# A change to a kernel

A Trainium2 kernel in raw Bass. Each change is traced through the code before it is run; then its result is given, and at the end why.

## The kernel

This version passes the check below. Parts that the changes do not touch are left out, as marked.

~~~python
from contextlib import ExitStack
import concourse.bass as bass
from concourse import mybir
F32 = mybir.dt.float32
I32 = mybir.dt.int32
U32 = mybir.dt.uint32
F16 = mybir.dt.float16
ALU = mybir.AluOpType
ACT = mybir.ActivationFunctionType
AX_X = mybir.AxisListType.X
P = 128
EPS = 1e-5
NODE_BLOCK = 125
RUN = 5
WINDOWS = 125
HOT_WINDOWS = 4
STEPS = 25
FIRST_GROUP = 2
HIDDEN = 24
# ... lines 20 to 25 stand in the diff
    H = U_i.shape[1]
    DH = D // P
    HH = H // P
    CHUNKS = N // STEPS
    NB = NODE_BLOCK
    BLOCKS = N // NB
# ... lines 32 to 47 left out
    X_CHUNK = 5
# ... lines 49 to 53 left out
    NORMS = [(0, 5), (5, 10), (10, 15), (15, 25)]
    B_LOW = 32
    CONSTS, LATER = 4, 6
    assert OUTS * HOT_WINDOWS == P and BLOCKS == NORMS[-1][1]
# ... lines 58 to 64 left out
    with ExitStack() as ctx:
        def sb(name, shape, dt=F32):
            return ctx.enter_context(nc.sbuf_tensor(name, shape, dt))
        def ps(name, shape, dt=F32):
            return ctx.enter_context(nc.psum_tensor(name, shape, dt))
        def sem(name):
            return ctx.enter_context(nc.semaphore(name))
# ... lines 72 to 84 left out
        dst_rows = early(EDGE_ROWS, EDGE_COLS, I32)
# ... lines 86 to 94 left out
        before = early(EDGE_ROWS, -(-ROW_PARTS * NW // 2), F16)[:, 0:ROW_PARTS * NW].rearrange("p (q w) -> p q w", q=ROW_PARTS)
        row_f = early(WIN_ROWS, WIN_BATCHES)
        row_i = early(WIN_ROWS, WIN_BATCHES, I32)
        in_row = early(WIN_ROWS, WIN_BATCHES)
        start_f = early(WIN_ROWS, WIN_BATCHES)
        start_i = early(WIN_ROWS, WIN_BATCHES, I32)
        win_edges = early(WIN_ROWS, WIN_BATCHES * WIN_EDGES * 2, I32).rearrange(
            "p (b e a) -> p b e a", b=WIN_BATCHES, a=2)
        row_thr = early(P, NW)
        win_rows = early(WIN_ROWS, WIN_BATCHES * ROW_LEN, I32).rearrange("p (b e) -> p b e", b=WIN_BATCHES)
# ... lines 105 to 116 left out
        LATE_KEYS = (3, 5)
        late_n = (LATE_KEYS[1] - LATE_KEYS[0]) * WIN_EDGES
        late_win = before_c[0:WIN_ROWS, 0:2 * late_n].bitcast(I32).rearrange("p (b e a) -> p b e a", a=2, e=WIN_EDGES)
# ... lines 120 to 129 left out
        g_dst = general(EDGE_COLS, I32)
        g_src = general(EDGE_COLS, I32)
# ... lines 132 to 134 left out
        g_src_now = general(2, I32)
# ... lines 136 to 145 left out
        iota = sb("iota", [P, P, 2], F16)
        covered = sb("covered", [P, 1])
        open_f = sb("open_f", [1, 1])
        open_i = sb("open_i", [1, 1], I32)
        ones = sb("ones", [P, 1])
# ... lines 151 to 154 left out
        minus_half = sb("minus_half", [P, 1])
# ... lines 156 to 162 left out
        w_exp = sb("w_exp", [P, 3], I32)
        w_scale = sb("w_scale", [P, 3])
        w_unscale = sb("w_unscale", [P, 3])
        w_half = sb("w_half", [P, 2])
        h16 = sb("h16", [P, 2, HH, CHUNKS], F16)
        gb = sb("gb", [P, 3, HH])
        gx_scale = sb("gx_scale", [P, 1])
        stats = sb("stats", [NB, BLOCKS, 6])
# ... lines 171 to 177 stand in the diff
        TB = 2
        z2T = sb("z2T", [P, 2, 2, DH, TB, NB], F16)
        n_half = COLS[0][1]
        gate = sb("gate", [P, 2, MT, n_half])
        ig = sb("ig", [P, 2, HH, n_half])
# ... lines 183 to 191 left out
        far_i = sb("far_i", [1, 1], I32)
        bank = [ps(f"bank{i}", [P, 512]) for i in range(8)]
        ps_count = [bank[2], bank[3], bank[4]]
        ps_sum = [bank[0], bank[1]]
        EARLY_SUMS = 8
        def sum_bank(turn):
            return bank[7] if turn == 0 else ps_sum[turn % 2]
        ps_zT = bank[5]
        ps_early = bank[7]
        ps_g = [bank[0], bank[1]]
        ps_x = [bank[2], bank[3]]
        ps_out = [bank[4], bank[6], bank[7]]
        ps_one = bank[5]
        KEY_ROUNDS = [(0, 1), (1, 3), LATE_KEYS]
        def edges_of(n):
            b0, b1 = KEY_ROUNDS[n]
            if KEY_ROUNDS[n] == LATE_KEYS:
# ... lines 209 to 217 left out
        def edges_at(a, b):
            slot = a if b == 0 else 2 * ((b - 1) % 2) + a
            return bank[7][:, slot * P:(slot + 1) * P]
# ... lines 221 to 229 left out
        table_set = sem("table_set")
# ... lines 231 to 244 left out
        keys_ready = sem("keys_ready")
# ... lines 246 to 254 left out
        w_hi = sem("w_hi")
        w_split = sem("w_split")
        b_hi = sem("b_hi")
        b_split = sem("b_split")
        uv_hi = sem("uv_hi")
# ... lines 260 to 266 stand in the diff
        stats_ready = sem("stats_ready")
        newton_seq = sem("newton_seq")
        aggregated = sem("aggregated")
        z_ready = sem("z_ready")
        zT_ps = sem("zT_ps")
        zT_hi = sem("zT_hi")
        zT_ready = sem("zT_ready")
        line_ps = sem("line_ps")
# ... lines 275 to 368 left out
        OUT_ALL = [(step, d) for step in range(STEPS) for d in range(HH)]
        PRODUCTS = [(0, 0), (1, 0), (0, 1)]
        SUM_AFTER = 4
        assert FULL == HIDDEN
        FINISH_AT, NORM_AT, TURN_AT, HIGH_AT, LOW_AT = 36, 55, 53, 54, 63
# ... lines 374 to 380 stand in the diff
            last = LAST_AT[place]
            if w in last:
                return BLOCKS - len(last) + last.index(w)
            if place != FINISH_AT:
                for b, later in enumerate(FIRST_LATER):
# ... lines 386 to 388 left out
            first = 0 if place == FINISH_AT else len(FIRST_LATER)
# ... lines 390 to 404 left out
        def gates_at(w, out=False):
            last = LAST_GATES_OUT if out else LAST_GATES
            def place(b, j1, u):
                if b in last:
                    return last[b][u]
                at = FIRST_GATES + FIRST_GATES_STEP * u if b == 0 else (j1 - 1) * BLOCKS + GATES_AT + GATES_STEP * u
                return at + (1 if out else 0)
            return [(b, (j0, j1), u) for b, (j0, j1) in enumerate(BATCHES) for u in range(UNITS)
                    if w == place(b, j1, u)]
# ... lines 414 to 416 left out
        LATE_O = bank[3]
# ... lines 418 to 449 left out
        def low_by_dve(t):
            return t >= BLOCKS - 4
        def lows_dve(t):
            return sum(low_by_dve(u) for u in range(t + 1))
        def lows_act(t):
# ... lines 455 to 461 stand in the diff
        assert len(HOTS_OF) == BLOCKS and sum(HOTS_OF) == OUTS
        def first_hots(j):
            return range(sum(HOTS_OF[:max(0, min(j, BLOCKS))]), sum(HOTS_OF[:max(0, min(j + 1, BLOCKS))]))
        def first_counts(j):
            return first_hots(j - HOTS_LATER)
# ... lines 467 to 471 left out
        def gates_bank(unit):
            return bank[4] if unit >= PAIRS * UNITS and unit < len(BATCHES) * UNITS and unit % 2 == 0 else bank[6]
# ... lines 474 to 497 left out
        def _(sp):
# ... lines 499 to 504 left out
            def load_x(c):
                js = slice(c * X_CHUNK, (c + 1) * X_CHUNK)
                for p0, p1 in SPLIT:
                    sp.dma_start(x_sb[p0:p1, js, :], x_steps[p0:p1, js, :]).then_inc(x_in[c], 16)
# ... lines 509 to 532 left out
            def store_out(t0, t1, done):
                for p0, p1 in SPLIT:
                    sp.dma_start(out_steps[p0:p1, t0:t1, :], x_sb[p0:p1, t0:t1, :]).then_inc(done, 16)
# ... lines 536 to 559 left out
        def _(pool):
            later = list(range(FIRST_GROUP, GROUPS_S))
            n_later = len(later)
            nc.gpsimd.iota(row_thr[:, 0:n_later * CHUNKS], pattern=[[RUN, n_later], [STEPS, CHUNKS]],
                           base=RUN * FIRST_GROUP, channel_multiplier=0,
                           allow_small_or_imprecise_dtypes=True).then_inc(iotas, 1)
            nc.gpsimd.iota(row_thr[:, n_later * CHUNKS:NW], pattern=[[RUN, GROUPS_S - n_later], [STEPS, CHUNKS]],
                           base=0, channel_multiplier=0, allow_small_or_imprecise_dtypes=True).then_inc(iotas, 1)
            nc.gpsimd.iota(col_thr[:, 0:n_later], pattern=[[RUN, n_later]], base=RUN * FIRST_GROUP,
                           channel_multiplier=STEPS, allow_small_or_imprecise_dtypes=True).then_inc(iotas, 1)
            nc.gpsimd.iota(col_thr[:, n_later:GROUPS_S], pattern=[[RUN, GROUPS_S - n_later]], base=0,
# ... lines 571 to 573 left out
            nc.gpsimd.memset(ones[:, :], 1.0).then_inc(consts, 1)
            nc.gpsimd.memset(ident[:, :], 0.0).then_inc(ident_zero, 1)
            pool.wait_ge(ident_zero, 1)
            nc.gpsimd.affine_select(out=ident[:, :], in_=ident[:, :], compare_op=ALU.not_equal, fill=1.0, base=0,
                                    pattern=[[-1, P]], channel_multiplier=1).then_inc(consts, 1)
# ... lines 579 to 584 stand in the diff
            nc.gpsimd.memset(edges_p[96:P, :], -1.0).then_inc(later_set, 1)
            pool.wait_ge(later_set, 1)
            nc.gpsimd.memset(ones16[:, :], 0.0).then_inc(ones_zero, 1)
            pool.wait_ge(ones_zero, 1)
            nc.gpsimd.memset(ones16[0:1, :], 1.0).then_inc(later_set, 1)
            nc.gpsimd.memset(ones16[B_LOW:B_LOW + 1, :], 1.0).then_inc(later_set, 1)
            pool.wait_ge(later_set, 3)
            nc.gpsimd.tensor_scalar(minus_one[:, :], ident[0:NB, 0:NB], -1.0, None, ALU.mult).then_inc(later_set, 1)
# ... lines 593 to 603 stand in the diff
                    to.rearrange("p e a -> p (e a)"), None, dst_src,
                    bass.IndirectOffsetOnAxis(ap=start_i[:, b:b + 1].bitcast(U32), axis=0),
                ).then_inc(win_edges_in[b], 16)
            nc.gpsimd.memset(counts[0][:, :, :, NB:P], 0.0).then_inc(later_set, 1)
            nc.gpsimd.memset(line[:, :, 2 * D:LINE], 1.0).then_inc(later_set, 1)
            pool.wait_ge(later_set, LATER)
            def first_norm(j):
                pool.wait_ge(rstd_ready, 1 + [j < j1 for j0, j1 in NORMS].index(True))
# ... lines 612 to 629 stand in the diff
                    roots[0] += 1
                    ins.then_inc(root_seq, 1)
                    pool.wait_ge(root_seq, roots[0])
                pool.wait_ge(variance_ready, turn + 1)
                link(nc.gpsimd.tensor_tensor(y, v, minus_half[0:NB, 0:1], ALU.pow))
                link(nc.gpsimd.tensor_scalar(t, y, v, y, ALU.mult, ALU.mult))
                link(nc.gpsimd.tensor_scalar(t, t, -0.5, 1.5, ALU.mult, ALU.add))
                nc.gpsimd.tensor_tensor(y, y, t, ALU.mult).then_inc(root_ready, 1)
            def early_old_part(t):
                if t == 1:
                    pool.wait_ge(e_start, 2)
                elif t >= SHARP:
                    pool.wait_ge(e_h, t - SHARP + 1)
# ... lines 643 to 653 stand in the diff
                    early_old_part(turn)
                root(turn, ORDER[turn])
            early_old_part(HIDDEN)
            def low_part(q, h, seen):
                c0, c1 = COLS[q]
# ... lines 659 to 662 left out
            def old_part(q, h, c):
                c0, c1 = COLS[q]
                nc.gpsimd.tensor_tensor(hc[:, q, :, 0:c1 - c0], h[:, :, c0:c1], c_st[:, c, :, c0:c1], ALU.mult
# ... lines 666 to 696 left out
            def run_round(done, starts):
# ... lines 698 to 704 left out
                low_part(0, h_start[:, :, :], done + starts)
                for r in range(RUN):
                    step(done + (starts + r), h_states[:, r - 1, :, :] if r else h_start[:, :, :],
                         h_states[:, r, :, :], r if r else C_START)
                with pool.Fori(1, GROUPS_S) as s:
                    for r in range(RUN):
                        step(s * RUN + (done + (starts + r)), h_step(s * RUN + (r - 1)), h_step(s * RUN + r), r)
            where_far(pool, general_blocks, run_round, None)
        @block.scalar
        def _(act):
            act.dma_start(w_sb[:, 0:DH * D].rearrange("p (d h) -> p d h", d=DH),
# ... lines 716 to 726 stand in the diff
                    act.wait_ge(zT_ps, j - 3)
                nc.scalar.activation(z[:, j % 4, :], x_sb[:, j, :], ACT.Identity, bias=shift[:, j:j + 1],
                                     scale=rstd[:, j:j + 1]).then_inc(z_ready, 1)
            def copy_keys(n):
                act.wait_ge(edges_ps, n + 1)
                for b in range(*KEY_ROUNDS[n]):
                    slot = 0 if b == 0 else 2 * ((b - 1) % 2)
                    nc.scalar.activation(
                        kp[:, b * OUTS:(b + 1) * OUTS, :, :].rearrange("p k a g -> p a k g"),
                        bank[7][:, slot * P:(slot + 2) * P].rearrange("p (a k g) -> p a k g", a=2, g=HOT_WINDOWS),
                        ACT.Copy).then_inc(keys_ready, 1)
            def line_high(t):
                act.wait_ge(line_ps, t + 1)
                nc.scalar.activation(line[:, t, D:2 * D], bank[t % 2][0:NB, 0:D], ACT.Copy).then_inc(line_hi, 1)
            def line_low(t):
                act.wait_ge(line_left, lows_act(t))
                nc.scalar.activation(line[:, t, 0:D], bank[t % 2][0:NB, 0:D], ACT.Copy).then_inc(line_low_act, 1)
# ... lines 744 to 754 left out
                n0, n = i - last, last + 1
                nc.scalar.activation(counts[g % 2][:, :, :, n0:n0 + n],
                                     ps_count[group % 3][0:NB, 0:n * KEYS].rearrange(
                                         "p (n r t) -> p r t n", n=n, r=RUN),
                                     ACT.Copy).then_inc(counted, 1)
# ... lines 760 to 780 stand in the diff
                    act.wait_ge(zT_ps, j + 1)
                    if j >= 3:
                        act.wait_ge(line_ps, j - 2)
                    nc.scalar.activation(zT[:, j % 3, 0, :, :],
                                         bank[5 + j % 2][:, 0:DH * NB].rearrange("p (d n) -> p d n", d=DH),
                                         ACT.Copy).then_inc(zT_hi, 1)
                if j in TURN_KEYS:
                    copy_keys(TURN_KEYS.index(j))
# ... lines 789 to 795 left out
            def gates_out(at, n):
                nonlocal tile
                if tile == 0:
                    act.wait_ge(gx_scales_ready, 4)
                    act.reg_load(gx_factor, gx_scale[0:1, 0:1].bitcast(I32))
# ... lines 801 to 823 left out
            def early_gate(t, m0, m1):
                act.wait_ge(e_ps, 2 * t - (1 if m0 == 0 else 0))
                if m0 > 0 and t >= SHARP:
                    act.wait_ge(e_h, t - SHARP + 1)
                nc.scalar.activation(gate_w[:, m0:m1, :],
                                     early_bank(t, m0)[:, 0:(m1 - m0) * CHUNKS].rearrange("p (m k) -> p m k", k=CHUNKS),
                                     ACT.Tanh, scale=gate_scale).then_inc(e_gate, 1)
# ... lines 831 to 837 stand in the diff
            for w in range(PLACES_END):
                if w + WINDOWS < NW:
                    counts_out(w + WINDOWS)
                if w == TURN_LATE_KEYS:
                    copy_keys(len(TURN_KEYS))
# ... lines 843 to 849 stand in the diff
                    n, u, w_from, w16 = uv_parts[UV_HIGH.index(w)]
                    nc.scalar.activation(w16[:, 0, :, n * H:(n + 1) * H], w_from[:, :, n, :], ACT.Copy,
                                         scale=uv_scale(n, u)).then_inc(uv_hi, 1)
                t = early_turn(w, E_SEED)
                if t:
# ... lines 855 to 868 left out
                for _, (j0, j1), u in gates_at(w, out=True):
                    gates_out(j0, j1 - j0)
# ... lines 871 to 890 left out
            def gate_ig(q, turn):
# ... lines 892 to 894 left out
                nc.scalar.activation(gate[:, q, 0:2 * HH, 0:n],
                                     ps_g[q][:, 0:2 * HH * n].rearrange("p (m k) -> p m k", k=n), ACT.Tanh,
                                     scale=gate_scale).then_inc(ig_gate[q], 1)
            def gate_o(q, turn):
# ... lines 899 to 901 left out
                nc.scalar.activation(gate[:, q, 2 * HH:MT, 0:n],
                                     ps_x[q][:, 0:HH * n].rearrange("p (m k) -> p m k", k=n), ACT.Tanh,
                                     scale=gate_scale).then_inc(o_gate[q], 1)
            def cell_tanh(q, turn, c, c0, c1):
                act.wait_ge(c_ready[q], turn)
                nc.scalar.activation(tc[:, q, :, 0:c1 - c0], c_st[:, c, :, c0:c1], ACT.Tanh,
# ... lines 908 to 945 left out
            def run_round(done, starts):
# ... lines 947 to 958 left out
                for q in range(2):
                    seed(q, first, done + 1)
                gates(0, 1, done + 1)
                for i in range(1, RUN * FIRST_GROUP):
                    turn = done + (1 + i)
# ... lines 964 to 967 left out
                with act.Fori(FIRST_GROUP, GROUPS_S) as s:
                    for r in range(RUN):
                        turn = s * RUN + (done + (1 + r))
                        seed(0, s * RUN + (r - RUN * FIRST_GROUP), turn)
                        gates(1, r, s * RUN + (done + r))
                        seed(1, s * RUN + (r - RUN * FIRST_GROUP), turn)
                        gates(0, (r + 1) % RUN, turn)
                gates(1, 0, done + STEPS)
            where_far(act, general_blocks, run_round, None)
        @block.tensor
        def _(pe):
            pe.wait_ge(col_set, 1)
            for k in range(ROW_PARTS):
                pe.wait_ge(before_ready, k + 1)
                for b in range(WIN_BATCHES):
                    mm = nc.tensor.matmul(bank[7][0:WIN_ROWS, b:b + 1], before[:, k, b * WIN_ROWS:(b + 1) * WIN_ROWS],
# ... lines 984 to 992 stand in the diff
                for n in range(n0, n1):
                    mm = nc.tensor.transpose(to[0:1, (n - n0) * P:(n - n0 + 1) * P], w_max[:, n:n + 1], ident[:, :])
                mm.then_inc(w_max_turned, 1)
            def spread_tops(n0, n1, to, times):
                pe.wait_ge(w_max_one, times)
                nc.tensor.matmul(to[:, 2 * P:2 * P + n1 - n0], ones_row[:, :], w_one[:, n0:n1], start=True, stop=True
# ... lines 999 to 1001 left out
            turn_tops(0, 1, bank[4], 1)
            keep_busy(WARM_TOPS)
            spread_tops(0, 1, bank[4], 1)
            keep_busy(WARM_FIRST)
            def turn_keys(n):
                b0, b1 = KEY_ROUNDS[n]
                pe.wait_ge(edges_placed, n + 1)
                if n:
                    pe.wait_ge(keys_ready, b0)
                if KEY_ROUNDS[n] == LATE_KEYS:
# ... lines 1012 to 1025 left out
                                 start=True, stop=True).then_inc(count_ps, 1)
            def sums(turn, s):
                of = counts[turn // RUN % 2][:, turn % RUN, s, :]
                nc.tensor.matmul(sum_bank(turn)[:, 0:D + 1], of, line[:, s, D:2 * D + 1],
                                 start=(s == 0), stop=False, skip_group_check=True)
                return nc.tensor.matmul(sum_bank(turn)[:, 0:D], of, line[:, s, 0:D],
# ... lines 1032 to 1043 stand in the diff
                    mm.then_inc(zT_ps, 1)
                for k in first_counts(j):
                    for w in range(windows_of(k), windows_of(k + 1)):
# ... lines 1047 to 1052 stand in the diff
                        pe.wait_ge(w_split, 1)
                        pe.wait_ge(b_split, 1)
                    if t >= 2 and low_by_dve(t - 2):
                        pe.wait_ge(line_low_dve, lows_dve(t - 2))
                    elif t >= 2:
                        pe.wait_ge(line_low_act, lows_act(t - 2))
                    nc.tensor.matmul(bank[t % 2][0:NB, 0:D], ones16[:, :], b16[:, :], start=True, stop=False)
                    parts = [(d, w_part, z_part) for w_part, z_part in PRODUCTS for d in range(DH)]
                    for n, (d, w_part, z_part) in enumerate(parts):
                        mm = nc.tensor.matmul(bank[t % 2][0:NB, 0:D], zT[:, t % 3, z_part, d, :],
                                              W16[:, w_part, d, :], start=False, stop=(n == len(parts) - 1))
                    mm.then_inc(line_ps, 1)
                t = j - 3
                if t >= 0 and not low_by_dve(t):
                    pe.wait_ge(line_hi, t + 1)
# ... lines 1068 to 1073 stand in the diff
                if j == BLOCKS + 2:
                    pe.wait_ge(counted, OUTS)
                    pe.wait_ge(keys_ready, KEY_ROUNDS[len(TURN_KEYS) - 1][1])
                    pe.wait_ge(later_set, LATER)
                    pe.wait_ge(line_low_act, lows_act(EARLY_SUMS - 1))
# ... lines 1079 to 1129 left out
            def early_product(to, m0, m1, v_part, h_part):
                for m in range(m0, m1):
                    for d in range(HH):
                        mm = nc.tensor.matmul(to[:, (m - m0) * CHUNKS:(m - m0 + 1) * CHUNKS],
# ... lines 1134 to 1139 left out
            def set_bits(have=()):
                for q, (c0, c1) in enumerate(COLS):
                    for to, m in ((ps_g[q], 2 * HH), (ps_x[q], HH)):
                        if any(to is b for b in have):
                            continue
                        mm = nc.tensor.matmul(to[:, 0:m * (c1 - c0)], V16[:, 0, 0, 0:P],
                                              V16[:, 0, 0, 0:m * (c1 - c0)], start=True, stop=True)
                mm.then_inc(bits_set, 1)
            for w in range(PLACES_END):
# ... lines 1149 to 1154 left out
                if w == TURN_LATE_KEYS:
                    turn_keys(len(TURN_KEYS))
                if w == 108:
                    pe.wait_ge(keys_ready, WIN_BATCHES)
# ... lines 1159 to 1176 left out
                for b, (j0, j1), u in gates_at(w):
                    gates_x(j1 - j0, b % 2, j1)
# ... lines 1179 to 1193 left out
                t = block_at(w, TURN_AT)
# ... lines 1195 to 1197 left out
            nc.tensor.matmul(ps_one[0:1, 0:1], covered[:, :], ones[:, 0:1], start=True, stop=True
                             ).then_inc(covered_ps, 1)
            def multiply(q, m0, m1, to, part, last):
# ... lines 1201 to 1203 left out
                for m in range(m0, m1):
                    for d in range(HH):
                        mm = nc.tensor.matmul(
                            to[:, m % (2 * HH) * n:(m % (2 * HH) + 1) * n], V16[:, v_part, d, m * P:(m + 1) * P],
# ... lines 1208 to 1238 left out
            for t in range(HIDDEN + 1, DONE + 1):
                n = t - HIDDEN
                for q in range(2):
                    full_products(q, n, n - 1, n)
                    for step, d in out_parts(t, q):
                        if (step, d) == (STEPS - 1, 1):
                            for a in range(NEAR_TESTS):
                                pe.wait_ge(near_ready, a + 1)
                                mm = nc.tensor.matmul(ps_one[0:1, 0:1], near[:, a:a + 1], ones[:, 0:1],
# ... lines 1248 to 1250 left out
            def general_block(j):
# ... lines 1252 to 1270 left out
                nc.tensor.matmul(ps_count[0][0:1, 0:1], covered[:, :], ones[:, 0:1], start=True, stop=True
# ... lines 1272 to 1280 left out
            def run_round(done, starts):
# ... lines 1282 to 1284 left out
                for r in range(RUN):
                    step(done + (starts + r), done + (1 + r))
                with pe.Fori(1, GROUPS_S) as s:
                    for r in range(RUN):
                        step(s * RUN + (done + (starts + r)), s * RUN + (done + (1 + r)))
# ... lines 1290 to 1294 left out
        def _(dve):
# ... lines 1296 to 1302 left out
            def link(ins):
                counted_op(ins)
                settle()
            def to_root(j0, j1):
                return nc.vector.tensor_scalar(var_eps[:, j0:j1], mv[:, j0:j1, 1], EPS, None, ALU.add)
            def rounded(t):
                link(nc.vector.tensor_scalar(t, t, ROUND, None, ALU.add))
                link(nc.vector.tensor_scalar(t, t, ROUND, None, ALU.subtract))
            def floor_of(to, t, n):
                link(nc.vector.tensor_scalar(to, t, 1.0 / n, -(n - 1) / (2.0 * n), ALU.mult, ALU.add))
                rounded(to)
            dve.wait_ge(iotas, 4)
            dve.wait_ge(dst_rows_in, 16 * len(SPLIT))
            link(nc.vector.tensor_copy(first_row, dst_rows[:, 0:EDGE_COLS:ROW_LEN]))
# ... lines 1317 to 1325 left out
            def chunk_stats(j0, j1):
                for j in range(j0, j1):
# ... lines 1328 to 1330 left out
            def chunk_to_root(n):
                j0, j1 = NORMS[n]
                for j in range(j0, j1):
                    dve.wait_ge(stats_ready, j + 1)
                    nc.vector.bn_aggr(mv[:, j, :], stats[:, j, :]).then_inc(aggregated, 1)
                dve.wait_ge(aggregated, j1)
                to_root(j0, j1).then_inc(var_ready, 1)
            def chunk_deviation(n):
                js = slice(*NORMS[n])
                ve, y, r = var_eps[:, js], rstd[:, js], newton[:, js]
                def done(ins):
                    nonlocal newtons
# ... lines 1343 to 1350 stand in the diff
                done(nc.vector.tensor_tensor(y, y, r, ALU.mult))
                nc.vector.scalar_tensor_tensor(out=shift[:, js], in0=mv[:, js, 0], scalar=-1.0, in1=y,
                                               op0=ALU.mult, op1=ALU.mult).then_inc(rstd_ready, 1)
            newtons = 0
            def top(n0, n1, of, times):
# ... lines 1356 to 1358 left out
            def scales(n0, n1, scale_to, of, times):
                dve.wait_ge(w_max_all, times)
                link(nc.vector.tensor_scalar(w_exp[:, n0:n1], of[:, 2 * P:2 * P + n1 - n0].bitcast(I32), 0x7F800000, None,
                                             ALU.bitwise_and))
                nc.vector.tensor_scalar(w_unscale[:, n0:n1].bitcast(I32), w_exp[:, n0:n1], -float(scale_to << 23), None,
                                        ALU.add).then_inc(unscales_ready, 1)
                nc.vector.tensor_scalar(w_scale[:, n0:n1].bitcast(I32), w_exp[:, n0:n1], -1.0,
                                        float((127 + 127 + scale_to) << 23), ALU.mult, ALU.add).then_inc(scales_ready, 1)
            def x_scales():
                dve.wait_ge(scales_ready, 2)
                dve.wait_ge(unscales_ready, 2)
                nc.vector.tensor_scalar(w_half[:, :], w_scale[:, 1:3], 0.5, None, ALU.mult).then_inc(scales_ready, 1)
                nc.vector.tensor_scalar(w_unscale[:, 2:3], w_unscale[:, 2:3], 0.5, None, ALU.mult
                                        ).then_inc(unscales_ready, 1)
                nc.vector.scalar_tensor_tensor(out=gx_scale[:, :], in0=w_unscale[:, 1:2], scalar=2.0,
                                               in1=w_scale[:, 2:3], op0=ALU.mult, op1=ALU.mult
                                               ).then_inc(gx_scales_ready, 1)
                for n in range(3):
                    nc.vector.tensor_scalar(gb[:, n, :], gb[:, n, :], w_scale[:, 2:3], 2.0 if n == 1 else 1.0,
                                            ALU.mult, ALU.mult).then_inc(gx_scales_ready, 1)
            def split_weights():
                dve.wait_ge(w_hi, 1)
                nc.vector.scalar_tensor_tensor(out=W16[:, 1, :, :],
                                               in0=w_sb[:, 0:DH * D].rearrange("p (d h) -> p d h", d=DH),
                                               scalar=w_scale[:, 0:1], in1=W16[:, 0, :, :], op0=ALU.mult,
# ... lines 1384 to 1386 left out
                nc.vector.scalar_tensor_tensor(out=b16[low, :], in0=w_sb[low, DH * D:(DH + 1) * D],
                                               scalar=w_scale[low, 0:1], in1=b16[low, :], op0=ALU.mult,
                                               op1=ALU.subtract).then_inc(b_split, 1)
            def window_starts(n):
                b0, b1 = KEY_ROUNDS[n]
                for b in range(b0, b1):
                    dve.wait_ge(win_rows_in[b], 16)
                    counted_op(nc.vector.scalar_tensor_tensor(
                        out=win_rows_f[:, b, :], in0=win_rows[:, b, :], scalar=col_thr[:, b:b + 1],
                        in1=ones[0:WIN_ROWS, 0:1].to_broadcast([WIN_ROWS, ROW_LEN]), op0=ALU.is_lt, op1=ALU.mult,
                        accum_out=in_row[:, b:b + 1]))
                settle()
                link(nc.vector.scalar_tensor_tensor(out=start_f[:, b0:b1], in0=row_f[:, b0:b1], scalar=float(ROW_LEN),
                                                    in1=in_row[:, b0:b1], op0=ALU.mult, op1=ALU.add))
                nc.vector.tensor_scalar(start_i[:, b0:b1], start_f[:, b0:b1], float(E - WIN_EDGES), None, ALU.min
                                        ).then_inc(starts_known, 1)
            def edge_places(n):
                b0, b1 = KEY_ROUNDS[n]
# ... lines 1405 to 1408 left out
                link(nc.vector.tensor_scalar(chunk, of_src, 1.0 / STEPS, -(STEPS - 1) / (2.0 * STEPS), ALU.mult, ALU.add))
                link(nc.vector.tensor_scalar(chunk, chunk, ROUND, None, ALU.add))
                link(nc.vector.tensor_scalar(chunk, chunk, ROUND, None, ALU.subtract))
# ... lines 1412 to 1416 left out
                nc.vector.scalar_tensor_tensor(out=key, in0=key, scalar=float(STEPS), in1=of_src,
                                               op0=ALU.mult, op1=ALU.add).then_inc(edges_placed, 1)
            def one_hots(k):
                if k % OUTS == 0:
                    dve.wait_ge(keys_ready, k // OUTS + 1)
# ... lines 1422 to 1425 left out
                nc.vector.tensor_tensor(hots[:, k % RING, :, :, 0:KEYS, :].rearrange("p a h n g -> p (a h) n g"),
                                        iota[:, 0:KEYS, :].unsqueeze(1).to_broadcast(of),
                                        pairs.unsqueeze(2).to_broadcast(of), ALU.is_equal).then_inc(hot_ready, 1)
            rows_ps = bank[7][0:WIN_ROWS, 0:WIN_BATCHES]
# ... lines 1430 to 1437 left out
            top(0, 1, bank[4], 1)
            chunk_stats(2, 3)
            scales(0, 1, 6, bank[4], 1)
# ... lines 1441 to 1446 left out
            def zT_low(t):
                dve.wait_ge(zT_hi, t + 1)
                nc.vector.tensor_tensor(zT[:, t % 3, 1, :, :],
                                        bank[5 + t % 2][:, 0:DH * NB].rearrange("p (d n) -> p d n", d=DH),
                                        zT[:, t % 3, 0, :, :], ALU.subtract).then_inc(zT_ready, 1)
            def line_low(t):
                dve.wait_ge(line_hi, t + 1)
                nc.vector.tensor_tensor(line[:, t, 0:D], bank[t % 2][0:NB, 0:D], line[:, t, D:2 * D],
# ... lines 1455 to 1494 left out
            def finish(j, turn):
# ... lines 1496 to 1499 left out
                link(nc.vector.tensor_scalar(inv[:, :], number, 1.0, w_scale[0:NB, 0:1], ALU.max, ALU.mult))
                link(nc.vector.reciprocal(inv[:, :], inv[:, :]))
                nc.vector.scalar_tensor_tensor(out=x_sb[:, j, :], in0=sum_bank(turn)[0:NB, 0:D], scalar=inv[:, 0:1],
                                               in1=x_sb[:, j, :], op0=ALU.mult, op1=ALU.add).then_inc(x1_ready, 1)
                dve.wait_ge(x1_ready, turn + 1)
# ... lines 1505 to 1511 stand in the diff
                nc.vector.tensor_scalar(z2[:, turn % 2, :], x_sb[:, j, :], mv[:, j, 0:1], rstd[:, j:j + 1],
                                        ALU.subtract, ALU.mult).then_inc(z2_ready, 1)
            def second_low(turn, buf, pos):
                dve.wait_ge(z2T_hi, turn + 1)
                nc.vector.tensor_tensor(z2T[:, buf, 1, :, pos, :],
                                        ps_zT[:, 0:DH * NB].rearrange("p (d n) -> p d n", d=DH),
                                        z2T[:, buf, 0, :, pos, :], ALU.subtract).then_inc(z2T_ready, 1)
            def count_covered():
                def key_test(to, value, op):
                    link(nc.vector.tensor_scalar(to.rearrange("p (k g) -> p k g", g=HOT_WINDOWS), kp[:, :, KEY, :],
                                                 value, None, op))
                key_test(inside, 0.0, ALU.is_ge)
                key_test(low_key, float(KEYS), ALU.is_lt)
                link(nc.vector.tensor_tensor(inside, inside, low_key, ALU.mult))
                nc.vector.tensor_reduce(covered[:, :], inside, AX_X, ALU.add).then_inc(covered_ready, 1)
# ... lines 1527 to 1533 left out
            def early_cell(t):
                dve.wait_ge(e_gate, 2 * t - 1)
                nc.vector.scalar_tensor_tensor(out=ig_w, in0=gate_w[:, 0:HH, :], scalar=1.0,
                                               in1=gate_w[:, HH:2 * HH, :], op0=ALU.add, op1=ALU.mult
# ... lines 1538 to 1540 left out
                of, to = early_cols(t)
                nc.vector.scalar_tensor_tensor(out=c_st[:, c_after(t), :, to], in0=hc_w[:, :, of], scalar=0.5,
                                               in1=ig_w[:, :, of], op0=ALU.mult, op1=ALU.add).then_inc(e_c, 1)
            def early_state(t):
                dve.wait_ge(e_tc, t)
                of, to = early_cols(t)
                state = nc.vector.scalar_tensor_tensor(out=h16[:, 0, :, to], in0=gate_w[:, 2 * HH:MT, of], scalar=1.0,
                                                       in1=tc_w[:, :, of], op0=ALU.add, op1=ALU.mult)
# ... lines 1549 to 1555 left out
            def early_exact(t):
                if t == HIDDEN:
                    dve.wait_ge(line_stored, 16)
                to = h_after(t) if t == HIDDEN else h_start[:, :, :]
                nc.vector.scalar_tensor_tensor(out=to, in0=gate_w[:, 2 * HH:MT, :], scalar=1.0, in1=tc_w,
                                               op0=ALU.add, op1=ALU.mult).then_inc(e_h, 1)
                if t + 1 < FULL:
                    return
# ... lines 1564 to 1570 stand in the diff
                    one_hots(group + HOTS_AHEAD)
                if w in weights_work:
                    weights_work[w]()
                b = block_at(w, FINISH_AT)
                if b is not None:
                    finish(ORDER[b], b)
                b = block_at(w, NORM_AT)
# ... lines 1578 to 1583 left out
                if w in UV_LOW:
                    n = UV_LOW[w]
                    m, u, w_from, w16 = uv_parts[n]
                    dve.wait_ge(uv_hi, n + 1)
                    nc.vector.scalar_tensor_tensor(out=w16[:, 1, :, m * H:(m + 1) * H], in0=w_from[:, :, m, :],
                                                   scalar=uv_scale(m, u),
                                                   in1=w16[:, 0, :, m * H:(m + 1) * H], op0=ALU.mult,
# ... lines 1591 to 1600 left out
            def new_part(q, turn):
# ... lines 1602 to 1604 left out
                nc.vector.scalar_tensor_tensor(out=ig[:, q, :, 0:n], in0=gate[:, q, 0:HH, 0:n], scalar=1.0,
                                               in1=gate[:, q, HH:2 * HH, 0:n], op0=ALU.add, op1=ALU.mult
                                               ).then_inc(ig_ready[q], 1)
            def cell(q, turn, c, c0, c1):
                dve.wait_ge(ig_ready[q], turn)
                nc.vector.scalar_tensor_tensor(out=c_st[:, c, :, c0:c1], in0=hc[:, q, :, 0:c1 - c0], scalar=0.5,
                                               in1=ig[:, q, :, 0:c1 - c0], op0=ALU.mult, op1=ALU.add
                                               ).then_inc(c_ready[q], 1)
            def state(q, to, n):
                return nc.vector.scalar_tensor_tensor(out=to, in0=gate[:, q, 2 * HH:MT, 0:n], scalar=1.0,
                                                      in1=tc[:, q, :, 0:n], op0=ALU.add, op1=ALU.mult)
# ... lines 1616 to 1653 left out
            def test_near(new, old, k0, k1, bound):
                a = near_tests[0]
                near_tests[0] += 1
                nc.vector.scalar_tensor_tensor(out=near_hits[:, a, :, 0:k1 - k0], in0=new[:, :, k0:k1], scalar=bound,
                                               in1=old[:, :, k0 + 1:k1 + 1], op0=ALU.add,
# ... lines 1659 to 1669 left out
            def add_out(step, d):
# ... lines 1671 to 1674 left out
                nc.vector.scalar_tensor_tensor(out=x_sb[:, step, cols], in0=ps_out[n % len(ps_out)][0:CHUNKS, 0:P],
                                               scalar=0.5, in1=x_sb[:, step, cols], op0=ALU.mult, op1=ALU.add
                                               ).then_inc(out_ready, 1)
            dve.wait_ge(sum_ps, BLOCKS)
            link(nc.vector.memset(h_start[:, :, 0:1], 0.0))
            for q in range(2):
                nc.vector.sem_inc(lo_ready[q], 1)
            for t in range(HIDDEN + 1, DONE + 1):
# ... lines 1683 to 1703 left out
                if n == 1:
                    dve.wait_ge(covered_ps, 1)
                    link(nc.vector.tensor_scalar(open_f[:, :], ps_one[0:1, 0:1], float(E), None, ALU.not_equal))
                    link(nc.vector.tensor_copy(open_i[:, :], open_f[:, :]))
# ... lines 1708 to 1713 left out
            nc.vector.tensor_scalar(far_i[:, :], ps_one[0:1, 0:1], float(P * 4 * HH * (CHUNKS - 1)), open_f[:, :],
# ... lines 1715 to 1717 left out
            def general_block(j):
                link(nc.vector.tensor_scalar(g_rel, g_key, -float(j * P), None, ALU.add))
                def one(e, b):
# ... lines 1721 to 1724 left out
                    nc.vector.tensor_scalar(g_hot[:, b, :], iota[0:EDGE_ROWS, :, 0], g_rel[:, bass.ds(e, 1)], None,
# ... lines 1726 to 1732 left out
            def general_blocks():
# ... lines 1734 to 1736 left out
                for of, row_length in ((g_src, NB), (g_dst, P)):
                    link(nc.vector.tensor_copy(g_rel, of))
                    floor_of(g_chunk, g_rel, STEPS)
                    link(nc.vector.scalar_tensor_tensor(out=g_rel, in0=g_chunk, scalar=-float(STEPS), in1=g_rel,
                                                        op0=ALU.mult, op1=ALU.add))
                    link(nc.vector.scalar_tensor_tensor(out=g_key, in0=g_rel, scalar=float(row_length), in1=g_chunk,
                                                        op0=ALU.mult, op1=ALU.add))
# ... lines 1744 to 1752 left out
            def run_round(done, starts):
                for q in range(2):
                    dve.wait_ge(h_ready[q], done + starts - 1)
                dve.wait_ge(lo_ready[0], done + starts - 1)
# ... lines 1757 to 1762 left out
                for q, (c0, c1) in enumerate(COLS):
                    dve.wait_ge(h_ready[q], done + starts)
                    nc.vector.tensor_scalar(h16[:, 0, :, c0:c1], h_start[:, :, c0:c1], 1.0, None, ALU.mult
# ... lines 1766 to 1775 left out
                for r in range(RUN):
                    for q in range(2):
                        step(q, done + (1 + r), h_states[:, r, :, :], (r + 1) % RUN)
                with dve.Fori(1, GROUPS_S) as s:
                    for r in range(RUN):
                        for q in range(2):
                            step(q, s * RUN + (done + (1 + r)), h_step(s * RUN + r), (r + 1) % RUN)
# ... lines 1783 to 1811 left out
~~~

## The check

Each version is built for the chip and then run in the instruction-level simulator with its race detector on. The run must end, and the outputs must be finite and agree with the reference within bounds. A version can fail by a data race, a semaphore race, a deadlock, NaN or inf, wrong values, a read of memory that it has not written, or a refusal by the build. The simulator fills memory that was never written with NaN and refuses most reads of bytes that still belong to an earlier tile. The race detector takes semaphore waits and drains, with what follows from them, as order. Queue order serves between TensorE's matmuls and transposes, except in the row-tile case below; on another engine it does not order a compute instruction's write after an earlier compute instruction's read, whatever the distance. It also counts as data races, when nothing orders them, two engines on one PSUM bank and 32-partition quadrant, reads included; two matmuls from different row tiles of one tiling mode into one bank and quadrant; and two Pool instructions in which different Q7 cores both read or both write the same 16 partitions, the cores being counted from each operand's start partition. A wait on an engine's compute instruction covers its earlier compute instructions. Most reads of SBUF or PSUM bytes last written under another tensor's name are refused, padding included.

## Change 1, to the kernel above

~~~diff
--- before.py
+++ after.py
@@ -20,6 +20,7 @@
 SHARP = 21
 FULL = 24
 STATE_TOL = 2.0 ** -18
+RSQRT_GUESS = 0x5F3759DF
 def kernel_body(nc, x, src, dst, dst_src, w_gnn, b_gnn, U_i, V_i, b_i, U_c, V_c, b_c, U_o, V_o, b_o, out):
     N, D = x.shape
     E = src.shape[0]
@@ -171,7 +172,6 @@
         mv = sb("mv", [NB, BLOCKS, 2])
         rstd = sb("rstd", [NB, BLOCKS])
         var_eps = sb("var_eps", [NB, BLOCKS])
-        sd = sb("sd", [NB, BLOCKS])
         newton = sb("newton", [NB, BLOCKS])
         shift = sb("shift", [NB, BLOCKS])
         z2 = sb("z2", [NB, 2, D])
@@ -260,7 +260,8 @@
         uv_split = sem("uv_split")
         rstd_ready = sem("rstd_ready")
         var_ready = sem("var_ready")
-        sqrt_ready = sem("sqrt_ready")
+        power_ready = sem("power_ready")
+        half_set = sem("half_set")
         variance_ready = sem("variance_ready")
         root_seq = sem("root_seq")
         root_ready = sem("root_ready")
@@ -374,7 +375,7 @@
         GATES_AT, GATES_STEP = 62, 8
         FIRST_LATER = (12, 11, 8)
         FIRST_GATES, FIRST_GATES_STEP, FIRST_TURN_LATER = 99, 4, 3
-        LAST_AT = {FINISH_AT: (561, 580, 605, 630), NORM_AT: (575, 587, 622, 632), TURN_AT: (576, 588, 625, 632),
+        LAST_AT = {FINISH_AT: (561, 580, 605, 630), NORM_AT: (575, 587, 622, 632), TURN_AT: (576, 588, 625, 635),
                    HIGH_AT: (577, 588, 625, 637), LOW_AT: (579, 589, 626, 634)}
         PLACES_END = 650
         def block_at(w, place):
@@ -455,7 +456,8 @@
             return t + 1 - lows_dve(t)
         PLACE_KEYS, TURN_KEYS = (4, 8), (5, 11)
         HOTS_FROM, HOTS_LATER = 6, 3
-        WARM_TOPS, WARM_FIRST, WARM_EACH = 8, 21, 1
+        WARM_TOPS, WARM_FIRST, WARM_EACH, WARM_KEYS = 8, 21, 1, 8
+        WARM_TURN, WARM_LINE = {14: 5, 15: 7}, {6: 3, 12: 4, 14: 3}
         HOTS_AHEAD = 3
         FIRST_HOTS = OUTS + HOTS_AHEAD
         HOTS_OF = [0] * HOTS_FROM + [2, 2, 1, 2, 1, 1, 1] + [2] * 11 + [0]
@@ -579,6 +581,13 @@
             nc.gpsimd.iota(iota[:, :, :], pattern=[[1, P], [0, 2]], base=0, channel_multiplier=0,
                            allow_small_or_imprecise_dtypes=True).then_inc(consts, 1)
             nc.gpsimd.memset(ones_row[:, :], 1.0).then_inc(consts, 1)
+            nc.gpsimd.memset(minus_half[:, :], -0.5).then_inc(half_set, 1)
+            pool.wait_ge(half_set, 1)
+            def first_power(n):
+                j0, j1 = NORMS[n]
+                pool.wait_ge(var_ready, n + 1)
+                nc.gpsimd.tensor_tensor(rstd[:, j0:j1], var_eps[:, j0:j1], minus_half[0:NB, 0:1].to_broadcast([NB, j1 - j0]),
+                                        ALU.pow).then_inc(power_ready, 1)
             pool.wait_ge(consts, 4)
             pool.wait_ge(before_ready, ROW_PARTS)
             nc.gpsimd.memset(late_edges[96:P, :], -1.0).then_inc(late_pads, 1)
@@ -593,11 +602,15 @@
             pool.wait_ge(later_set, 4)
             pool.wait_ge(rows_known, 1)
             for b in range(WIN_BATCHES):
+                if b == 2:
+                    first_power(0)
                 pool.indirect_dma_start(
                     win_rows[:, b, :], None, dst.rearrange("(r c) -> r c", c=ROW_LEN),
                     bass.IndirectOffsetOnAxis(ap=row_i[:, b:b + 1].bitcast(U32), axis=0),
                 ).then_inc(win_rows_in[b], 16)
             for b in range(WIN_BATCHES):
+                if b == 1:
+                    first_power(1)
                 pool.wait_ge(starts_known, 1 + [b < b1 for b0, b1 in KEY_ROUNDS].index(True))
                 to = win_edges[:, b, :, :] if b < LATE_KEYS[0] else late_win[:, b - LATE_KEYS[0], :, :]
                 pool.indirect_dma_start(
@@ -612,18 +625,19 @@
                 pool.wait_ge(zT_ps, j - 3)
                 nc.gpsimd.tensor_scalar(z[:, j % 4, :], x_sb[:, j, :], rstd[:, j:j + 1], shift[:, j:j + 1],
                                         ALU.mult, ALU.add).then_inc(z_pool, 1)
+            first_power(2)
             for j in range(BLOCKS):
+                if j == NORMS[3][0]:
+                    first_power(3)
                 if z_by_pool(j):
                     first_norm(j)
-            nc.gpsimd.memset(minus_half[:, :], -0.5).then_inc(root_seq, 1)
             nc.gpsimd.memset(h16[:, 0, :, :], 0.0).then_inc(e_start, 1)
             pool.wait_ge(edges_ps, len(TURN_KEYS))
             for b in range(*LATE_KEYS):
                 pool.wait_ge(win_edges_in[b], 16)
             pool.wait_ge(line_ps, BLOCKS)
             nc.gpsimd.memset(counts[1][:, :, :, NB:P], 0.0).then_inc(pads_set, 1)
-            roots = [1]
-            pool.wait_ge(root_seq, 1)
+            roots = [0]
             def root(turn, j):
                 y, t, v = rstd[:, j:j + 1], newton[:, j:j + 1], var_eps[:, j:j + 1]
                 def link(ins):
@@ -643,11 +657,11 @@
                 else:
                     pool.wait_ge(e_hi, t - 1)
                 nc.gpsimd.tensor_tensor(hc_w, h_start[:, :, :] if t >= SHARP else h16[:, 0, :, :], c_st[:, c_before(t), :, :], ALU.mult).then_inc(e_hc, 1)
-            for turn in range(BLOCKS):
+            for turn in range(BLOCKS - 1):
                 if turn == 3:
                     pool.wait_ge(edges_ps, len(KEY_ROUNDS))
                     nc.gpsimd.memset(c_st[:, :, :, :], 0.0).then_inc(e_start, 1)
-                if 3 <= turn < BLOCKS - 1:
+                if turn >= 3:
                     early_old_part(turn - 2)
                 if turn == BLOCKS - 2:
                     early_old_part(turn - 1)
@@ -716,11 +730,6 @@
                           w_gnn.rearrange("(a p) h -> p a h", p=P)).then_inc(w_in, 16)
             with nc.allow_non_contiguous_dma("bias to every partition"):
                 act.dma_start(w_sb[:, DH * D:(DH + 1) * D], b_gnn.partition_broadcast(P)).then_inc(w_in, 16)
-            def deviation(n):
-                j0, j1 = NORMS[n]
-                act.wait_ge(table_set, 1)
-                act.wait_ge(var_ready, n + 1)
-                nc.scalar.activation(sd[:, j0:j1], var_eps[:, j0:j1], ACT.Sqrt).then_inc(sqrt_ready, 1)
             def first_norm(j):
                 act.wait_ge(rstd_ready, 1 + [j < j1 for j0, j1 in NORMS].index(True))
                 if j >= 4:
@@ -760,21 +769,14 @@
             gate_scale = act.alloc_register("gate_scale")
             gx_factor = act.alloc_register("gx_factor")
             act.wait_ge(consts, 1)
-            nc.scalar.activation(sd[0:1, 0:1], ones[0:1, 0:1], ACT.Sqrt).then_inc(table_set, 1)
+            nc.scalar.activation(tc[0:1, 0, 0, 0:1], ones[0:1, 0:1], ACT.Tanh).then_inc(table_set, 1)
             act.wait_ge(scales_ready, 1)
             nc.scalar.activation(W16[:, 0, :, :], w_sb[:, 0:DH * D].rearrange("p (d h) -> p d h", d=DH), ACT.Copy,
                                  scale=w_scale[:, 0:1]).then_inc(w_hi, 1)
             nc.scalar.activation(b16[:, :], w_sb[0:B_LOW + 1, DH * D:(DH + 1) * D], ACT.Copy,
                                  scale=w_scale[0:B_LOW + 1, 0:1]).then_inc(b_hi, 1)
-            deviation(0)
             first_norm(0)
             for j in range(BLOCKS + 3):
-                if j == 3:
-                    deviation(1)
-                if j == 7:
-                    deviation(2)
-                if j == 13:
-                    deviation(3)
                 if j + 1 < BLOCKS and not z_by_pool(j + 1):
                     first_norm(j + 1)
                 if j < BLOCKS:
@@ -831,7 +833,7 @@
             def early_tanh(t):
                 of, to = early_cols(t)
                 if t == 1:
-                    act.wait_ge(table_set, 2)
+                    act.wait_ge(table_set, 1)
                 act.wait_ge(e_c, t)
                 nc.scalar.activation(tc_w[:, :, of], c_st[:, c_after(t), :, to], ACT.Tanh, scale=0.5).then_inc(e_tc, 1)
             UV_HIGH = (56, 62, 68, 74, 80, 86)
@@ -843,7 +845,6 @@
                 if w == 97:
                     act.wait_ge(unscales_ready, 3)
                     act.reg_load(gate_scale, w_unscale[0:1, 2:3].bitcast(I32))
-                    nc.scalar.activation(tc[0:1, 0, 0, 0:1], ones[0:1, 0:1], ACT.Tanh).then_inc(table_set, 1)
                 if w in UV_HIGH:
                     if w == UV_HIGH[0]:
                         act.wait_ge(scales_ready, 3)
@@ -984,9 +985,9 @@
                                           ones_col[0:EDGE_ROWS, 0:1], start=(k + b == 0), stop=(k == ROW_PARTS - 1),
                                           skip_group_check=True)
             mm.then_inc(before_ps, 1)
-            def keep_busy(n):
+            def keep_busy(n, to=bank[3][:, 0:2 * P]):
                 for _ in range(n):
-                    nc.tensor.matmul(bank[3][:, 0:2 * P], iota[:, :, 0], iota[:, :, :].rearrange("p n g -> p (n g)"),
+                    nc.tensor.matmul(to, iota[:, :, 0], iota[:, :, :].rearrange("p n g -> p (n g)"),
                                      start=True, stop=True)
             def turn_tops(n0, n1, to, times):
                 pe.wait_ge(w_max_ready, times)
@@ -1032,12 +1033,13 @@
                                         start=False, stop=(s == BLOCKS - 1), skip_group_check=True)
             for j in range(BLOCKS + 3):
                 if j < BLOCKS:
+                    if j >= 2:
+                        pe.wait_ge(zT_ready, j - 1)
+                    keep_busy(WARM_TURN.get(j, 0), bank[5 + j % 2][:, 2 * P:4 * P])
                     if z_by_pool(j):
                         pe.wait_ge(z_pool, zs_pool(j))
                     else:
                         pe.wait_ge(z_ready, j + 1 - zs_pool(j))
-                    if j >= 2:
-                        pe.wait_ge(zT_ready, j - 1)
                     for d in range(DH):
                         mm = nc.tensor.transpose(bank[5 + j % 2][:, d * NB:(d + 1) * NB],
                                                  z[:, j % 4, d * P:(d + 1) * P], ident[0:NB, 0:NB])
@@ -1047,6 +1049,10 @@
                         count(w)
                 t = j - 2
                 if 0 <= t < BLOCKS:
+                    if j in WARM_LINE:
+                        if j > TURN_KEYS[1]:
+                            pe.wait_ge(keys_ready, KEY_ROUNDS[1][1])
+                        keep_busy(WARM_LINE[j], bank[3 if j < TURN_KEYS[1] else 7][:, 0:2 * P])
                     pe.wait_ge(zT_ready, t + 1)
                     if t == 0:
                         pe.wait_ge(later_set, 4)
@@ -1068,6 +1074,8 @@
                     nc.tensor.matmul(bank[t % 2][0:NB, 0:D], minus_one[:, :], line[:, t, D:2 * D], start=False,
                                      stop=True, skip_group_check=True).then_inc(line_left, 1)
                 if j in TURN_KEYS:
+                    if j == TURN_KEYS[0]:
+                        keep_busy(WARM_KEYS)
                     turn_keys(TURN_KEYS.index(j))
                 if j < HOTS_FROM + HOTS_LATER:
                     keep_busy(WARM_EACH)
@@ -1343,8 +1351,7 @@
                     newtons += 1
                     ins.then_inc(newton_seq, 1)
                     dve.wait_ge(newton_seq, newtons)
-                dve.wait_ge(sqrt_ready, n + 1)
-                done(nc.vector.reciprocal(y, sd[:, js]))
+                dve.wait_ge(power_ready, n + 1)
                 done(nc.vector.tensor_tensor(r, y, y, ALU.mult))
                 done(nc.vector.tensor_tensor(r, r, ve, ALU.mult))
                 done(nc.vector.tensor_scalar(r, r, -0.5, 1.5, ALU.mult, ALU.add))
@@ -1505,7 +1512,20 @@
                 link(nc.vector.bn_stats(stats[:, j, :], x_sb[:, j, :]))
                 link(nc.vector.bn_aggr(mv[:, j, :], stats[:, j, :]))
                 to_root(j, j + 1).then_inc(variance_ready, 1)
+            def last_root(j):
+                y, t, v = rstd[:, j:j + 1], newton[:, j:j + 1], var_eps[:, j:j + 1]
+                dve.wait_ge(variance_ready, BLOCKS)
+                link(nc.vector.tensor_scalar(y.bitcast(I32), v.bitcast(I32), -0.5, float(RSQRT_GUESS), ALU.mult, ALU.add))
+                for three in (3.0, 12.0):
+                    link(nc.vector.tensor_scalar(t, y, v, y, ALU.mult, ALU.mult))
+                    link(nc.vector.tensor_scalar(y, t, -three, y, ALU.add, ALU.mult))
+                link(nc.vector.tensor_scalar(t, y, v, y, ALU.mult, ALU.mult))
+                link(nc.vector.tensor_scalar(t, t, -0.5 / 4096.0, 1.5 / 16.0, ALU.mult, ALU.add))
+                dve.wait_ge(root_ready, BLOCKS - 1)
+                nc.vector.tensor_tensor(y, y, t, ALU.mult).then_inc(root_ready, 1)
             def second_norm(j, turn):
+                if turn == BLOCKS - 1:
+                    last_root(j)
                 dve.wait_ge(root_ready, turn + 1)
                 if turn >= 2:
                     dve.wait_ge(z2T_ps, turn - 1)
@@ -1564,7 +1584,7 @@
                 dve.wait_ge(e_hi, t)
                 dve.wait_ge(e_h, t - SHARP + 2)
                 nc.vector.tensor_tensor(h16[:, 1, :, :], to, h16[:, 0, :, :], ALU.subtract).then_inc(e_lo, 1)
-            UV_LOW = {69: 0, 74: 1, 79: 2, 128: 3, 152: 4, 165: 5}
+            UV_LOW = {64: 0, 71: 1, 77: 2, 128: 3, 152: 4, 165: 5}
             for w in range(PLACES_END):
                 group, pos, _ = out_group(w + WINDOWS)
                 if pos == 0 and group + HOTS_AHEAD < GROUPS:
~~~

### Trace

1. Hunks in order.
- Constant `RSQRT_GUESS`; `sd` and `sqrt_ready` go; `power_ready` and `half_set` come.
- Last `TURN_AT` 632 to 635; `WARM_*` tables.
- Pool: early `minus_half` memset, `first_power(n)` at four places, `roots = [0]`, root loop one turn shorter.
- ACT: `deviation` goes, the Tanh preload comes first, and the `table_set` wait drops from 2 to 1.
- PE: `keep_busy(n, to)` with new targets in banks 3, 5, 6 and 7; `zT_ready` wait moved up.
- DVE: Newton starts from `power_ready`; `last_root`; three `UV_LOW` places.

2. Is `minus_half` written before use, and are the counts right? The memset increments `half_set`, and `pool.wait_ge(half_set, 1)` follows, so every later Pool read of it is ordered, `root` included. The old memset took `root_seq` to 1 with `roots = [1]`; now `roots = [0]`, so the first `link` waits for 1. The counts agree.

3. `first_power(0)`: Pool waits `var_ready` 1, reads `var_eps[:, 0:5]`, writes `rstd[:, 0:5]`. DVE waits `power_ready` 1 before `done(tensor_tensor(r, y, y))` and then rewrites `y`. The last call, n = 3, covers columns 15:25 with `power_ready` 4. The operands are SBUF fp32 from partition 0 on both sides, so the Pool cores keep their own partitions. The later DVE write of `var_eps[:, j]` in `finish` comes after the `power_ready` waits. No PSUM operand reaches Pool. Values: var^-0.5 is what the reciprocal of the square root gave, and Newton still follows.

4. Could `first_power` close a cycle? Call 0 stands before window DMA b = 2. DVE's `window_starts(0)` needs b = 0, already issued; `window_starts(1)` needs b = 2. Call 1 stands after edge DMA 0, and call 2 after all window DMAs, hence after `starts_known` 3. The order of DVE's `chunk_to_root`, `chunk_deviation` and `window_starts` calls is in omitted lines, as is `z_by_pool`. The printed lines show no cycle, but this place stays the least certain.

5. ACT: the Tanh preload writes `tc[0:1, 0, 0, 0:1]` once, after `consts` 1. `early_tanh(1)` waits `table_set` 1, which the preload supplies. The second increment and the wait for 2 go together, so nothing waits for a missing increment in the printed code. `first_norm(0)` still waits `rstd_ready`, which follows `var_ready` through Pool and DVE, so removing `deviation` loses no order for `x_sb`, `rstd` or `shift`. Copy and Identity need no Sqrt table; the Trainium skill's ScalarE page says cheap functions such as copy and identity are in every set.

6. PE warm matmuls in banks 5 and 6. At j = 14 the target is `bank[5][:, 256:512]`, at j = 15 `bank[6]`. The preceding wait is `zT_ready` 13 at j = 14: DVE has finished block 12, having waited `zT_hi` 13, so both readers of bank 5 are done. At j = 15 `zT_ready` 14 does the same for block 13 in bank 6. Transposes use columns 0:250. Clearing the bits hurts no open group, since the transposes here do not accumulate. The operands of these TensorE writes all start at partition 0, so no row tiles differ.

7. Warm matmuls in banks 3 and 7. `WARM_KEYS` at j = 5 and `WARM_LINE` at j = 6 use bank 3. `HOTS_OF` is zero through index 5 and counts lag by 3, so the first count falls at j = 9; no ACT reader of bank 3 exists yet. At j = 12 and 14 the target is bank 7. Its readers are the key copies; `pe.wait_ge(keys_ready, 3)` covers rounds 0 and 1, batches 0, 1 and 2. Could that wait hang? ACT's round 1 copy in its j = 11 pass needs `zT_ps` 12, `line_ps` 9 and `edges_ps` 2, all issued by PE by the end of j = 11. It is reachable. The next bank 7 uses, the early sums, come from PE at j = 27 and start with `start=(s == 0)`.

8. Pool loop: `range(BLOCKS - 1)` runs turns 0..23. Turn 3 gives `early_old_part(1)`, turn 23 gives 21, 22 and 23, then `root(23)`, then `early_old_part(HIDDEN)` gives 24. No part is lost. `root_ready` reaches 24 from Pool.

9. `last_root` at turn 24: does the algebra hold? Bits of v times -0.5 plus the guess, computed in fp32, lose a few low bits, negligible for a seed. With a = v·y0²: y becomes (a-3)·y0 = -2·y1. Next t = 4·v·y1², and y = (t-12)(-2·y1) = 16·y2. Then t = 256·v·y2², and -0.5·t/4096 + 1.5/16 = (1.5 - 0.5·v·y2²)/16; the product is y3. Signs and scales are right, and three steps bring the seed to fp32 accuracy.

10. Order in `last_root`: each step is `link`ed, so same-engine reads of `t` and `y` are settled. The two pointer scalars `v` and `y` are both fp32, so they have the same dtype, as the Trainium skill's Vector page requires. DVE waits `root_ready` 24 before its own increment to 25, so Pool and DVE increments cannot be mistaken for one another. Then `second_norm` waits 25. Column j of `rstd` and `newton` is touched by no Pool root of turns 0..23. Its first-norm readers finished before the lines and sums that `finish` consumed.

11. Places: PE's last turn at 635 follows DVE's norm at 632 and precedes ACT's high copy at 637. DVE blocks at 634 until `z2T_hi` 25. PE's work at 632 to 634 now stands in front of that turn; ACT already had to pass its own places through 637 first. The exact early-step places are omitted, and no printed line makes PE there need a DVE item after 634.

12. `UV_LOW` 64, 71, 77 need `uv_hi` 1, 2, 3 from ACT places 56, 62, 68. Each producer is earlier, and `scales_ready` 3 is waited for by ACT at 56.

13. Weighing: values, banks and semaphore counts close. The riskiest new access is the warm write to bank 7 at j = 12, closed by `pe.wait_ge(keys_ready, KEY_ROUNDS[1][1])`. The residual doubt is a hang through Pool's new `var_ready` waits or the moved turn. The forecast is a pass.

Verdict before the run: it passes the check (chance of passing: 80 in 100).

### Result

The version passed the check. It also gave the right result on a Trainium2 chip.

## Why change 1 passed

A near version failed with a data race:

~~~text
PsumBankConflict: PSUM bank conflict (core 0): Activation READ(bank5) and the earlier PE WRITE(bank5) both use PSUM bank 5, partitions 0-31, and nothing orders them: the earlier instruction is PE instruction #120 and engine Activation is only synchronized with PE instructions through #117.
Prior Instruction I-5795 :  PE Matmult out=[dt.float32@bank5_set+256:[[512, 128], [1, 256]]] in=[dt.float16@iota_set:[[256, 128], [1, 256]], dt.float16@iota_set:[[256, 128], [2, 128]]] start_tensor_calc=True stop_tensor_calc=True tile_size=(128, 128) tile_position=(0, 0) 
[cut]
~~~

From that version to this one:

~~~diff
--- before.py
+++ after.py
@@ -1050,5 +1050,8 @@
                 t = j - 2
                 if 0 <= t < BLOCKS:
-                    keep_busy(WARM_LINE.get(j, 0), bank[5 + j % 2][:, 2 * P:4 * P])
+                    if j in WARM_LINE:
+                        if j > TURN_KEYS[1]:
+                            pe.wait_ge(keys_ready, KEY_ROUNDS[1][1])
+                        keep_busy(WARM_LINE[j], bank[3 if j < TURN_KEYS[1] else 7][:, 0:2 * P])
                     pe.wait_ge(zT_ready, t + 1)
                     if t == 0:
~~~

The easiest place to break is a warm matmul after block `j`'s transposes. `mm.then_inc(zT_ps, 1)` has released ACT to read `bank[5 + j % 2]`, with nothing to make it wait for later PE writes. The near version put `keep_busy(WARM_LINE.get(j, 0), bank[5 + j % 2][:, 2 * P:4 * P])` there. The message names that shape, `bank5_set+256`, as PE instruction #120, with ACT synchronized only through #117. The pair is likely the `zT[:, j % 3, 0, :, :]` copy and a warm matmul behind the last transpose. Disjoint columns do not help: the check and the Trainium skill's PSUM page both go by bank and 32-partition quadrant.

This version moves those matmuls to `bank[3 if j < TURN_KEYS[1] else 7]`. At j = 6 bank 3 has no count to be read, since the first counts come at j = 9. At j = 12 and 14 bank 7 is guarded by `pe.wait_ge(keys_ready, KEY_ROUNDS[1][1])`, value 3: the three key copies of the two early rounds are done. `WARM_TURN` may stay in banks 5 and 6 because it stands between `pe.wait_ge(zT_ready, j - 1)` and the transposes whose `zT_ps` releases ACT. A version without the `keys_ready` wait was not run.

The trace in hindsight. The forecast was right. Steps 6 and 7 decided it: warm writes precede the transposes in banks 5 and 6, and use bank 3 or guarded bank 7 afterwards.

Step 7 is false in "Its readers are the key copies": DVE also reads bank 7 through `rows_ps`. Those reads stand earlier on DVE than the keys, and `pe.wait_ge(edges_placed, n + 1)` covers them.

Step 4 (DVE call order), step 11 (early-step places) and step 6's "columns 0:250" (`D` is not printed) rested on left-out lines. The pass settles the doubts about a hang.

To carry over. When filler matmuls are added to a PSUM bank, check for each whether it stands before or after the semaphore increment that releases the bank's reader; one placed after it needs another bank or 32-partition quadrant, or a wait that covers that reader, even at disjoint columns.
